# A change to a kernel

A Trainium2 kernel in raw Bass. Each change is traced through the code before it is run; then its result is given, and at the end why.

## The inputs

From the reference program:

~~~python
kernel_name = 'mk_macaron_d1_jaxref_r4_3b79d4'
_drawn_inputs = setup_inputs
def setup_inputs(seed: int=0):
    np.random.seed(seed)
    _w = jnp.asarray
    def _L0_attn_setup():
        import jax, jax.numpy as jnp
        import numpy as np
        from jax import lax
        B, T, HID, NH = (4, 512, 256, 16)
        D = HID // NH
        LN_EPS = 1e-05
        NORM_EPS = 1e-06
        key = jax.random.key(seed)
        ks = jax.random.split(key, 3)
        s = 0.02
        return {'x': jax.random.normal(ks[0], (B, T, HID), jnp.float32), 'ln_g': jnp.ones((HID,), jnp.float32), 'ln_b': jnp.zeros((HID,), jnp.float32), 'w_qkvb': jax.random.normal(ks[1], (HID, 4 * HID), jnp.float32) * s, 'b_qkvb': jnp.zeros((4 * HID,), jnp.float32), 'w_out': jax.random.normal(ks[2], (HID, HID), jnp.float32) * s, 'b_out': jnp.zeros((HID,), jnp.float32)}
    _L0_attn_in = _L0_attn_setup()
    def _L0_ffn_setup():
        import jax, jax.numpy as jnp
        import numpy as np
        D_IN, D_HID = (256, 1024)
        def _ternary(key, shape):
            return jax.random.randint(key, shape, -1, 2).astype(jnp.float32)
        def _tlin(x, w, s):
            return jnp.einsum('bsi,oi->bso', x, w) * s
        key = jax.random.key(seed)
        ks = jax.random.split(key, 12)
        inv = lambda fan: 1.0 / np.sqrt(fan).astype(np.float32)
        return {'x': jax.random.normal(ks[0], (4, 512, D_IN), dtype=jnp.float32), 'w1_w': _ternary(ks[1], (D_HID, D_IN)), 'w1_s': jax.random.uniform(ks[2], (D_HID,), dtype=jnp.float32) * inv(D_IN), 'w2_w': _ternary(ks[3], (D_HID, D_IN)), 'w2_s': jax.random.uniform(ks[4], (D_HID,), dtype=jnp.float32) * inv(D_IN), 'h1_w': _ternary(ks[5], (D_HID, D_HID)), 'h1_s': jax.random.uniform(ks[6], (D_HID,), dtype=jnp.float32) * inv(D_HID), 'h2_w': _ternary(ks[7], (D_HID, D_HID)), 'h2_s': jax.random.uniform(ks[8], (D_HID,), dtype=jnp.float32) * inv(D_HID), 'w3_w': _ternary(ks[9], (D_IN, D_HID)), 'w3_s': jax.random.uniform(ks[10], (D_IN,), dtype=jnp.float32) * inv(D_HID)}
    _L0_ffn_in = _L0_ffn_setup()
    _d = {'L0_attn_x': _L0_attn_in['x'], 'L0_attn_ln_g': _L0_attn_in['ln_g'], 'L0_attn_ln_b': _L0_attn_in['ln_b'], 'L0_attn_w_qkvb': _L0_attn_in['w_qkvb'], 'L0_attn_b_qkvb': _L0_attn_in['b_qkvb'], 'L0_attn_w_out': _L0_attn_in['w_out'], 'L0_attn_b_out': _L0_attn_in['b_out'], 'L0_ffn_w1_w': _L0_ffn_in['w1_w'], 'L0_ffn_w1_s': _L0_ffn_in['w1_s'], 'L0_ffn_w2_w': _L0_ffn_in['w2_w'], 'L0_ffn_w2_s': _L0_ffn_in['w2_s'], 'L0_ffn_h1_w': _L0_ffn_in['h1_w'], 'L0_ffn_h1_s': _L0_ffn_in['h1_s'], 'L0_ffn_h2_w': _L0_ffn_in['h2_w'], 'L0_ffn_h2_s': _L0_ffn_in['h2_s'], 'L0_ffn_w3_w': _L0_ffn_in['w3_w'], 'L0_ffn_w3_s': _L0_ffn_in['w3_s']}
    _x0 = _d['L0_attn_x']
    _d['L0_attn_x'] = jax.random.normal(jax.random.fold_in(jax.random.key(seed), 1), (4, 1024, 256), dtype=_x0.dtype)
    del _x0
    return _d
def setup_inputs(seed=0):
    import zlib
    import numpy as np
    out = dict(_drawn_inputs(seed))
    spreads = {'L0_attn_ln_g': (1.0, 0.2),
     'L0_attn_ln_b': (0.0, 0.1),
     'L0_attn_b_qkvb': (0.0, 0.1),
     'L0_attn_b_out': (0.0, 0.1)}
    factors = {}
    for name, (base, spread) in spreads.items():
        noise = np.random.default_rng([zlib.crc32(name.encode()), seed]).standard_normal(out[name].shape)
        drawn = base * np.exp(spread * noise) if base else spread * noise
        out[name] = jnp.asarray(drawn.astype(out[name].dtype))
    for name, factor in factors.items():
        out[name] = (out[name] * factor).astype(out[name].dtype)
    return out
~~~

## The kernel

This version passes the check below. Parts that the changes do not touch are left out, as marked.

~~~python
from contextlib import ExitStack
import concourse.bass as bass
from concourse import mybir
F32 = mybir.dt.float32
F16 = mybir.dt.float16
ALU = mybir.AluOpType
ACT = mybir.ActivationFunctionType
AX = mybir.AxisListType
P = 128
B, T, HID = 4, 1024, 256
NH, D = 16, 16
FF = 1024
LN_EPS = 1e-5
NORM_EPS = 1e-6
KT_IN = HID // P
KT_FF = FF // P
SLAB_T = 128
SLABS = T // SLAB_T
N = B * SLAB_T
C = 16
CH = SLAB_T // C
# ... lines 22 to 25 left out
ITEMS = GP * CH
RUNS = 2 * ITEMS
COLS = KT_IN * N
HALVES = 2
HCH = CH // HALVES
HRUNS = RUNS // HALVES
RING = 4
PAR = {}
for _name, _n in (("w1_s", KT_FF), ("w2_s", KT_FF), ("h1_s", KT_FF), ("h2_s", KT_FF), ("w3_s", KT_IN),
                  ("ln_g", KT_IN), ("ln_b", KT_IN), ("b_qkvb", 4 * KT_IN), ("b_out", KT_IN)):
    PAR[_name] = (sum(n for _, n in PAR.values()), _n)
NPAR = sum(n for _, n in PAR.values())
W_AT = {}
for _name, _n in (("w1", KT_IN * FF), ("w2", KT_IN * FF), ("h1", KT_FF * FF), ("h2", KT_FF * FF), ("w3", KT_FF * HID)):
    W_AT[_name] = (sum(n for _, n in W_AT.values()), _n)
W_COLS = sum(n for _, n in W_AT.values())
# ... lines 42 to 44 left out
W_DONE = {name: -(-(at + n) // W_PIECE) for name, (at, n) in W_AT.items()}
KK = [(t, t) for t in range(1, C)]
QK = [(t, t + 1) for t in range(C)]
KK_AT = [HRUNS * t * (t - 1) // 2 for t in range(C + 1)]
DOTS = HALVES * (len(KK) + len(QK))
DOT_KK = [h * len(KK) for h in range(HALVES)]
DOT_QK = [HALVES * len(KK) + h * len(QK) for h in range(HALVES)]
SPLITS = DOT_QK[1] - DOT_KK[1]
PAIR_BUFFERS, HALF_BUFFERS = 4, 3
L2, L3, LO = 2 * KT_FF, 2 * KT_FF + 4 * KT_FF, 2 * KT_FF + 8 * KT_FF
SLOTS = LO + KT_FF
FFN_BANKS = 4
FFN_S, FFN_V = 4 * KT_FF, KT_IN
FFN_U = FFN_S + FFN_V
# ... lines 59 to 65 left out
CHUNK_STEPS = 1 + 2 * (C - 1)
ATT_STEPS = STEP_KNORM + CH * CHUNK_STEPS + 1
TICKS = 2 * SLOTS
ACT_LAG, POOL_LAG = 2, 3
E_PROJ = [2, 3, 4, 5, 8, 9, 10, 11]
E_NORM, E_KROOT = 7, 10
# ... lines 72 to 98 stand in the diff
    return ATT_USES[:j + 1].count(who)
def dots_beside(c):
    if 1 <= c < HCH:
        return range(DOT_KK[1] + 5 * (c - 1), DOT_KK[1] + 5 * c)
    if c >= HCH:
        return range(DOT_QK[0] + 4 * (c - HCH), DOT_QK[0] + 4 * (c - HCH) + 4)
# ... lines 105 to 108 left out
DOT_TICK = {DOT_KK[0] + i: E_RETR[0] + 2 + 2 * i // 3 for i in range(len(KK))}
for _c in range(CH):
    DOT_TICK.update({q: E_RETR[_c] + 3 + 3 * i // 2 for i, q in enumerate(dots_beside(_c))})
DOT_TICK.update({DOT_QK[1] + i: E_STATE[-1] + 2 + i for i in range(len(QK))})
U_DOT, U_RETR = {}, {}
for _e in range(TICKS):
    for _c in range(CH):
        if _e == E_RETR[_c]:
            U_RETR[_c] = U_SCAN + len(U_DOT) + len(U_RETR)
    for _q in [q for q, e in DOT_TICK.items() if e == _e]:
        U_DOT[_q] = U_SCAN + len(U_DOT) + len(U_RETR)
U_OUT = U_SCAN + DOTS + CH
# ... lines 121 to 123 left out
def is_split(q):
    return DOT_KK[1] <= q < DOT_QK[1]
def dots_at(tick, split=None):
    return [q for q, e in DOT_TICK.items() if e == tick and split in (None, is_split(q))]
def dot(q):
    if q < DOT_QK[0]:
        h, j = divmod(q, len(KK))
        return (False, h) + KK[j]
    h, j = divmod(q - DOT_QK[0], len(QK))
    return (True, h) + QK[j]
def build(nc, x, w, wqkvb, wout, par, out):
    with ExitStack() as ctx:
# ... lines 136 to 154 left out
        X = sb("X", [P, RING, KT_IN, N])
        xc = sb("xc", [P, KT_IN, N])
        xn = sb("xn", [P, KT_IN, N])
        roots = sb("roots", [P, 2, N])
        feature_sum = roots[:, 1, :]
        xn_hi = sb("xn_hi", [P, KT_IN, N], F16)
        xn_lo = sb("xn_lo", [P, KT_IN, N], F16)
        gate = sb("gate", [P, 2, N])
# ... lines 163 to 190 left out
        x_loaded, par_loaded, att_w_loaded, w_staged, stored = (sem(n) for n in (
            "x_loaded", "par_loaded", "att_w_loaded", "w_staged", "stored"))
        masks_step, masks_ready, side_ready, consts_ready, u_zeroed, w_ready = (sem(n) for n in (
            "masks_step", "masks_ready", "side_ready", "consts_ready", "u_zeroed", "w_ready"))
        ln_summed, ln_filled, ln_read, ln_squared, ln_sq_summed, ln_inverted, ln_rooted, ln_normed = (sem(n) for n in (
            "ln_summed", "ln_filled", "ln_read", "ln_squared", "ln_sq_summed", "ln_inverted", "ln_rooted", "ln_normed"))
        ln_hi, ln_lo = sem("ln_hi"), sem("ln_lo")
        ffn_filled, ffn_read, ffn_added = sem("ffn_filled"), sem("ffn_read"), sem("ffn_added")
# ... lines 199 to 210 left out
        def weight(name, k, m):
            at, n = W_AT[name]
            width = HID if name == "w3" else FF
            a = at + k * width + m * P
            return w_sb[:, a:a + P]
        def slab(s):
            return X[:, bass.ds(s % RING, 1), :, :].rearrange("p s k n -> p (s k) n")
# ... lines 218 to 221 left out
        def at_chunk(ap, c):
            return ap.rearrange("p (g c b t) -> p g c b t", c=CH, b=2, t=C)[:, :, c, :, :]
# ... lines 224 to 230 left out
        def retr(c):
            return att_bank[U_RETR[c] % ATT_BANKS][:, 0:GB * 2 * C].rearrange("p (g w) -> p g w", w=2 * C)
        u_view = u_ps.rearrange("p (g n t) -> p g n t", n=4, t=C)[:, :, 0::3, :]
        def ffn_ps(off, j):
            return ffn_bank[(off + j) % FFN_BANKS][:, :]
        def pair(buf, q):
# ... lines 237 to 275 stand in the diff
        def by_itself(call, job, second, ln, ffn, lag=0):
            whole_norm(job, ln)
            for k in range(SLOTS):
                if second:
                    for part in [p for p, e in LN_SECOND.items() if e == k]:
                        ln(part, second)
                if k >= lag:
                    ffn(call, k - lag)
        @block.sync
        def _(sp):
            def load(s, slot):
                sp.dma_start(X[:, bass.ds(slot, 1), :, :], x[:, bass.ds(s, 1), :, :]).then_inc(x_loaded, 16)
            def store(s, slot):
                sp.dma_start(out[:, bass.ds(s, 1), :, :], X[:, bass.ds(slot, 1), :, :]).then_inc(stored, 16)
            def stage_piece(i):
                if i >= W_STAGES:
                    sp.wait_ge(w_ready, i - W_STAGES + 1)
                a = i % W_STAGES * W_PIECE
                sp.dma_start(stage[:, a:a + W_PIECE], w[:, i * W_PIECE:(i + 1) * W_PIECE]).then_inc(w_staged, 16)
                sp.wait_ge(w_staged, 16 * (i + 1))
            sp.dma_start(par_sb[:, :], par).then_inc(par_loaded, 16)
            load(0, 0)
            sp.wait_ge(x_loaded, 16)
            for i in range(W_PIECES):
                stage_piece(i)
                if i == 2:
                    load(1, 1)
            sp.dma_start(wqkvb_sb[:, :, :], wqkvb).then_inc(att_w_loaded, 16)
            sp.dma_start(wout_sb[:, :, :], wout).then_inc(att_w_loaded, 16)
# ... lines 305 to 319 stand in the diff
            pool.memset(average[:, :], 1.0 / HID).then_inc(masks_ready, 1)
            pool.memset(head_ones[:, :], 1.0).then_inc(masks_step, 1)
            pool.wait_ge(masks_step, 1)
            view = head_ones[:, :].rearrange("p (h i) -> p h i", i=D)
            pool.affine_select(out=view, in_=view, compare_op=ALU.is_ge, fill=0.0, base=0,
                               pattern=[[-D, HP], [0, D]], channel_multiplier=1).then_inc(masks_step, 1)
# ... lines 326 to 329 left out
            pool.wait_ge(side_ready, 5)
            def ln(part, job):
                i, s, kind, n, _ = job
                if part == "sum":
                    if kind == "ffn1":
                        pool.wait_ge(x_loaded, s * 16 + 16)
# ... lines 336 to 349 stand in the diff
                if part == "low" and kind == "att":
# ... lines 351 to 357 stand in the diff
                pool.wait_ge(hid_hi_ready, n * UNITS + (u + 1))
                pool.tensor_tensor(hid_lo[layer % 2][:, m, :], hid[:, u % 3, :], hid_hi[layer % 2][:, m, :],
                                   ALU.subtract).then_inc(hid_lo_ready, 1)
            def ffn(call, k):
                n, _, _ = call
                if k < L2 and k % 2:
                    m = k // 2
                    pool.wait_ge(ffn_read, n * FFN_S + (2 * m + 2))
                    pool.tensor_tensor(hid[:, m % 3, :], hid[:, m % 3, :], gate[:, m % 2, :], ALU.mult).then_inc(hid_mixed, 1)
                    if m >= 1:
                        low(n, m - 1)
                elif k == L2:
                    low(n, KT_FF - 1)
                elif L2 <= k < LO and k % 8 == 7:
                    u = KT_FF + (k - L2) // 8 * 2
                    low(n, u)
                    low(n, u + 1)
            def make_pairs(s, q):
# ... lines 376 to 378 left out
                if q >= PAIR_BUFFERS:
                    if is_split(q - PAIR_BUFFERS):
                        pool.wait_ge(pairs_ready, s * DOTS + (q - PAIR_BUFFERS + 1))
# ... lines 382 to 390 left out
            def make_kz(s, c):
                if c >= 1:
                    pool.wait_ge(dstate_ready, s * CH + c)
                pool.wait_ge(k_turned, s * CH + (c + 1))
# ... lines 395 to 399 left out
            def attention(s, e):
                for q in dots_at(e + LOW_LEAD, True):
                    low_pairs(s, q)
                for split, lead in PAIR_LEAD.items():
                    for q in dots_at(e + lead, split):
                        make_pairs(s, q)
                for c in range(CH):
                    if e == E_RETR[c] + 6:
# ... lines 408 to 416 stand in the diff
            act.mul(w3_half[:, :], par_sb[:, PAR["w3_s"][0]:PAR["w3_s"][0] + KT_IN], 0.5).then_inc(consts_ready, 1)
            act.mul(ln_gain[:, :], par_sb[:, PAR["ln_g"][0]:PAR["ln_g"][0] + KT_IN],
                    (1.0 + LN_EPS) ** -0.5).then_inc(consts_ready, 1)
            act.wait_ge(consts_ready, 2)
            def ln(part, job):
# ... lines 422 to 429 stand in the diff
                    act.activation(r, r, ACT.Sqrt).then_inc(ln_rooted, 1)
                if part == "y_root" and kind == "att":
                    act.wait_ge(y_inverted, s * 1 + 1)
                    act.activation(roots[:, 0, :], roots[:, 0, :], ACT.Sqrt).then_inc(y_rooted, 1)
                if part == "apply":
                    act.wait_ge(ln_normed, i * 1 + 1)
                    if kind == "att":
                        for k in range(KT_IN):
                            act.activation(xn[:, k, :], xn[:, k, :], ACT.Identity, scale=ln_gain[:, k:k + 1],
                                           bias=p("ln_b", k)).then_inc(att_normed, 1)
                    else:
                        act.copy(xn_hi[:, :, :], xn[:, :, :]).then_inc(ln_hi, 1)
# ... lines 442 to 446 left out
            def ffn(call, k):
                n, off, _ = call
                if k < L2:
                    m = k // 2
                    act.wait_ge(ffn_filled, n * FFN_U + (k + 1))
                    if k % 2 == 0:
                        if m >= 2:
                            act.wait_ge(hid_mixed, n * KT_FF + (m - 1))
                        act.activation(gate[:, m % 2, :], ffn_ps(off, k), ACT.Silu, scale=p("w1_s", m)).then_inc(ffn_read, 1)
                    else:
                        if m >= 3:
                            act.wait_ge(hid_lo_ready, n * UNITS + (m - 2))
                        act.activation(hid[:, m % 3, :], ffn_ps(off, k), ACT.Copy, scale=p("w2_s", m)).then_inc(ffn_read, 1)
                        if m >= 1:
                            high(n, m - 1)
                elif k == L2:
                    high(n, KT_FF - 1)
                elif L2 <= k < LO and k % 8 == 7:
                    u = KT_FF + (k - L2) // 8 * 2
                    for i in range(2):
                        j = KT_FF + u + i
                        layer, m = divmod(u + i, KT_FF)
                        act.wait_ge(ffn_filled, n * FFN_U + (j + 1))
                        act.wait_ge(hid_lo_ready, n * UNITS + (u + i - 2))
                        act.activation(hid[:, (u + i) % 3, :], ffn_ps(off, j), ACT.Gelu,
                                       scale=p(("h1_s", "h2_s")[layer - 1], m)).then_inc(ffn_read, 1)
                    for i in range(2):
                        act.wait_ge(ffn_read, n * FFN_S + (KT_FF + u + i + 1))
                        high(n, u + i)
            def project(s, i):
                j, use = PROJ[i], U_PROJ[i]
                which, g = divmod(j, KT_IN)
                cols = slice(g * N, (g + 1) * N)
                ps = att_bank[use % ATT_BANKS][:, :]
                dest = (KQ[:, 1, cols], k_raw[:, cols], V[:, cols], beta[:, cols])[which]
                act.wait_ge(att_filled, s * ATT_U + (use + 1))
                if which == 1:
                    act.activation(k_sq[:, cols], ps, ACT.Square, bias=p("b_qkvb", j))
                act.activation(dest, ps, ACT.Sigmoid if which == 3 else ACT.Identity, bias=p("b_qkvb", j)).then_inc(att_read_s, 1)
# ... lines 486 to 490 left out
            def attention(s, e):
# ... lines 492 to 496 left out
                if e == E_KROOT:
                    act.wait_ge(att_step, s * ATT_STEPS + STEP_KNORM)
                    act.activation(k_sq[:, :], k_sq[:, :], ACT.Sqrt).then_inc(k_rooted, 1)
                for c in range(CH):
                    if e == E_RETR[c] + 2:
                        act.wait_ge(resid_taken, s * CH + (c + 1))
# ... lines 503 to 511 stand in the diff
            of_head = head_ones[:, :].rearrange("p (q b w) -> p q b w", b=2, w=D)[:, :, :, 0]
            nc.vector.tensor_reduce(quad_ones[:, :], of_head, AX.X, ALU.add).then_inc(side_ready, 1)
            nc.vector.tensor_reduce(side_ones[:, :], of_head.rearrange("p q b -> p b q"), AX.X, ALU.add).then_inc(side_ready, 1)
            nc.vector.tensor_scalar(head_minus[:, :], head_ones[:, :], -1.0, None, ALU.mult).then_inc(side_ready, 1)
            nc.vector.tensor_copy(head_ones16[:, :], head_ones[:, :]).then_inc(side_ready, 1)
            nc.vector.tensor_scalar(head_minus16[:, :], head_ones[:, :], -1.0, None, ALU.mult).then_inc(side_ready, 1)
# ... lines 518 to 524 left out
            def ln_center(job):
                i, s, _, _, ys = job
                if not is_zero(ys):
                    dve.wait_ge(y_added, ys * 1)
                dve.wait_ge(ln_filled, i * 2 + 1)
                nc.vector.tensor_tensor(xc[:, :, :], slab(s), both(ln_bank[:, :]), ALU.subtract).then_inc(ln_read, 1)
            def ln_offset(job):
                i, s, kind, _, _ = job
                dve.wait_ge(ln_filled, i * 2 + 2)
                if kind == "att":
                    nc.vector.tensor_scalar(roots[:, 1, :], ln_bank[:, :], LN_EPS * LN_EPS / (1 + LN_EPS), None, ALU.add).then_inc(att_offset, 1)
                nc.vector.tensor_scalar(roots[:, 0, :], ln_bank[:, :], LN_EPS, None, ALU.add).then_inc(ln_read, 1)
            def ln_recip(job, quarter=None):
                i, s, kind, _, _ = job
                if not quarter:
                    if kind == "att":
# ... lines 541 to 543 left out
                r = roots[:, 1 if kind == "att" else 0, :]
                if quarter is not None:
# ... lines 546 to 549 left out
            def ln_invert(job):
                ln_offset(job)
                ln_recip(job)
            def ln_part(job, part):
                if isinstance(part, str):
                    dict(center=ln_center, offset=ln_offset, invert=ln_invert, norm=ln_norm)[part](job)
                else:
                    ln_recip(job, part)
            def ln_norm(job):
                i, s, kind, _, ys = job
                dve.wait_ge(ln_rooted, i * 1 + 1)
                if not is_zero(ys):
                    dve.wait_ge(att_read_s, ys * AS - CH)
                r = roots[:, 1 if kind == "att" else 0, :]
                nc.vector.tensor_tensor(xn[:, :, :], xc[:, :, :], both(r), ALU.mult).then_inc(ln_normed, 1)
                if kind == "att":
                    dve.wait_ge(ln_read, i * 2 + 2)
                    nc.vector.reciprocal(roots[:, 0, :], roots[:, 0, :]).then_inc(y_inverted, 1)
            def ffn_out(call):
                n, off, s = call
                xs = slab(s)
                for m in range(KT_IN):
                    j = FFN_S + m
                    dve.wait_ge(ffn_filled, n * FFN_U + (j + 1))
                    nc.vector.scalar_tensor_tensor(xs[:, m, :], ffn_ps(off, j), w3_half[:, m:m + 1],
                                                   xs[:, m, :], ALU.mult, ALU.add).then_inc(ffn_added, 1)
# ... lines 576 to 590 left out
            def take_dots(s, q):
                of_q, h, t, w = dot(q)
                ps = packed(use(s, U_DOT[q])[:, 0:HRUNS * w], w)
                if not of_q:
                    nc.vector.tensor_tensor(packed(NK[:, h, KK_AT[t]:KK_AT[t + 1]], w), ps,
                                            half(beta[:, :], h)[:, :, :, t:t + 1].to_broadcast([P, GP, 2 * HCH, w]),
                                            ALU.mult).then_inc(att_read_v, 1)
                    return
                buf = half(V[:, :], 0)[:, :, :, 0:w] if q % 2 else packed(qk_u[:, 0:HRUNS * w], w)
                nc.vector.tensor_tensor(buf, ps, half(U[:, :], h)[:, :, :, 0:w], ALU.mult).then_inc(att_read_v, 1)
                dve.wait_ge(att_read_v, s * AV + reads("V", U_DOT[q]))
                summed = nc.vector.tensor_reduce(half(O_in[:, :], h)[:, :, :, t], buf, AX.X, ALU.add)
                if q == DOTS - 1:
                    summed.then_inc(att_step, 1)
            def chunk(s, c, beside, call, job):
# ... lines 606 to 617 left out
                if c >= 2:
                    dve.wait_ge(kz_ready, s * CH + (c - 1))
                nc.vector.transpose(KTr[:, c % 2, :, :], at_chunk(KQ[:, 0, :], c).rearrange("p g b t -> p g (b t)")).then_inc(k_turned, 1)
                resid = retr(c)[:, :, 0:C]
                dve.wait_ge(att_filled, s * ATT_U + (U_RETR[c] + 1))
                nc.vector.tensor_tensor(four(resid), at_chunk(V[:, :], c), four(resid), ALU.subtract).then_inc(resid_ready, 1)
                dve.wait_ge(resid_ready, s * CH + (c + 1))
                heads = terms[:, :, :, 0].rearrange("p t g -> p g t")
                nc.vector.tensor_tensor(four(heads), four(resid), at_chunk(beta[:, :], c), ALU.mult).then_inc(resid_taken, 1)
                dve.wait_ge(resid_taken, s * CH + (c + 1))
                step(nc.vector.tensor_copy(u_view[:, :, :, 0], four(terms[:, 0, :, 0:1])[:, :, :, 0]))
                for t in range(1, C):
                    if c == 0:
                        take_dots(s, DOT_KK[0] + t - 1)
                        dve.wait_ge(att_read_v, s * AV + reads("V", U_DOT[DOT_KK[0] + t - 1]))
                    last_step()
# ... lines 634 to 642 stand in the diff
                last_step()
                nc.vector.transpose(Uz[:, :, :, :].rearrange("p g b w -> p (g b w)"), u_ps).then_inc(u_ready, 1)
                for q in dots:
                    take_dots(s, q)
                beside("d")
                dve.wait_ge(dstate_ready, s * CH + (c + 1))
                nc.vector.tensor_tensor(state_bd[:, :, :].rearrange("p g (q w) -> p g q w", w=32),
                                        state_ps.rearrange("p (g w) -> p g w", w=32).unsqueeze(2).to_broadcast([P, GB, QUADS, 32]),
                                        head_ones[:, :].rearrange("p (q w) -> p q w", w=32).unsqueeze(1).to_broadcast([P, GB, QUADS, 32]),
                                        ALU.mult).then_inc(state_ready, 1)
# ... lines 653 to 661 stand in the diff
                if att_job:
                    ln_invert(att_job)
                xs = slab(s)
                for m in range(KT_IN):
# ... lines 666 to 671 stand in the diff
                ln_center(job)
                ln_invert(job)
                ln_norm(job)
                if second:
                    for i in range(W_PIECES):
                        convert(i)
                    ln_center(second)
# ... lines 679 to 711 stand in the diff
                i = job[0]
                if part == "mean":
                    pe.wait_ge(ln_summed, i * 1 + 1)
                    if not is_zero(i):
                        pe.wait_ge(ln_read, i * 2)
                if part == "var":
                    pe.wait_ge(ln_sq_summed, i * 1 + 1)
                if part in ("mean", "var"):
                    nc.tensor.matmul(ln_bank[:, :], average[:, :], feature_sum, start=True, stop=True).then_inc(ln_filled, 1)
            def bank_free(call, j):
                n, _, _ = call
# ... lines 723 to 725 left out
                elif not is_zero(n):
                    if i + FFN_V >= 0:
                        pe.wait_ge(ffn_added, n * FFN_V + (i + 1))
                    else:
                        pe.wait_ge(ffn_read, n * FFN_S + (i + FFN_V + 1))
            def ffn(call, k, starting=False):
                n, off, _ = call
# ... lines 733 to 735 left out
                if k < L2:
# ... lines 737 to 740 left out
                    bank_free(call, k)
                    name = "w2" if up else "w1"
                    for kk in range(KT_IN):
                        for part, v in enumerate((xn_hi, xn_lo)):
                            mm = nc.tensor.matmul(ffn_ps(off, k), weight(name, kk, m), v[:, kk, :],
                                                  start=kk == 0 and part == 0, stop=kk == KT_IN - 1 and part == 1)
# ... lines 747 to 750 left out
                if kk == 0:
                    if pair == 0:
                        loaded(name)
                    for i in range(2):
                        bank_free(call, 2 * KT_FF + layer * KT_FF + 2 * pair + i)
                if pair == 0:
                    pe.wait_ge(hid_lo_ready, n * UNITS + (layer * KT_FF + kk + 1))
                for i in range(2):
                    j = 2 * KT_FF + layer * KT_FF + 2 * pair + i
                    for part, v in enumerate((hid_hi[layer % 2], hid_lo[layer % 2])):
                        mm = nc.tensor.matmul(ffn_ps(off, j), weight(name, kk, 2 * pair + i), v[:, kk, :],
                                              start=kk == 0 and part == 0, stop=kk == KT_FF - 1 and part == 1)
# ... lines 763 to 774 left out
            def project(s, i):
                ps, j = att_use(s, U_PROJ[i]), PROJ[i]
                for k in range(KT_IN):
                    mm = nc.tensor.matmul(ps[:, :], wqkvb_sb[:, k, j * P:(j + 1) * P], xn[:, k, :], start=k == 0, stop=k == KT_IN - 1)
                mm.then_inc(att_filled, 1)
            def dots(s, q):
                pe.wait_ge(pairs_ready, s * DOTS + (q + 1))
# ... lines 782 to 789 left out
            def retrieve(s, c):
                if c == 0:
                    pe.wait_ge(k_ready, s * KT_IN + KT_IN)
                pe.wait_ge(state_ready, s * CH + (c + 1))
                ps = att_use(s, U_RETR[c])
                for g in range(GB):
                    cols = KQ[:, :, :].rearrange("p w (i n) -> p w i n", n=32)[:, :, (g // 2) * CH + c, (g % 2) * C:(g % 2 + 1) * C]
                    mm = nc.tensor.matmul(ps[:, g * 2 * C:(g + 1) * 2 * C], state_bd[:, g, :], cols, start=True, stop=True)
                mm.then_inc(att_filled, 1)
            def update(s, c):
                pe.wait_ge(kz_ready, s * CH + (c + 1))
                pe.wait_ge(u_ready, s * CH + (c + 1))
# ... lines 802 to 805 left out
            def att_out(s):
                pe.wait_ge(o_ready, s * 1 + 1)
                for m in range(KT_IN):
                    ps = att_use(s, U_OUT + m)
                    for k in range(KT_IN):
                        mm = nc.tensor.matmul(ps[:, :], wout_sb[:, k, m * P:(m + 1) * P], O[:, k * N:(k + 1) * N], start=k == 0, stop=k == KT_IN - 1)
                    mm.then_inc(att_filled, 1)
            def attention(s, e):
# ... lines 814 to 823 left out
                for c in range(CH):
                    if e == E_RETR[c]:
                        retrieve(s, c)
                    if e == E_STATE[c]:
                        update(s, c)
                for q in dots_at(e):
                    dots(s, q)
                if e == E_OUT:
# ... lines 832 to 847 stand in the diff
    from concourse.bass_utils import run_bass_kernel_spmd
    def of(name):
        return np.asarray(inputs["L0_" + name])
    def rows(a):
        return np.ascontiguousarray(a.reshape(-1, P, a.shape[-1]).transpose(1, 0, 2))
    x = of("attn_x").reshape(2, 2, SLABS, CH, C, KT_IN, P)
    x = np.ascontiguousarray(x.transpose(6, 2, 5, 0, 3, 1, 4)).reshape(P, SLABS, KT_IN, N)
# ... lines 855 to 864 left out
    args = [nc.dram_tensor(f"in_{n}", list(a.shape), F32, kind="ExternalInput").ap() for n, a in arrays.items()]
    out = nc.dram_tensor("out", list(x.shape), F32, kind="ExternalOutput").ap()
    build(nc, *args, out)
    r = run_bass_kernel_spmd(nc, [{f"in_{n}": a for n, a in arrays.items()}], core_ids=[0])
    y = np.asarray(r.results[0]["out"]).reshape(P, SLABS, KT_IN, 2, CH, 2, C)
    return np.ascontiguousarray(y.transpose(3, 5, 1, 4, 6, 2, 0)).reshape(B, T, HID)
~~~

## The check

Each version is built for the chip and then run in the instruction-level simulator with its race detector on. The run must end, and the outputs must be finite and agree with the reference within bounds. A version can fail by a data race, a semaphore race, a deadlock, NaN or inf, wrong values, a read of memory that it has not written, or a refusal by the build. The simulator fills memory that was never written with NaN and refuses most reads of bytes that still belong to an earlier tile.

## Change 1, to the kernel above

~~~diff
--- before.py
+++ after.py
@@ -72,27 +72,66 @@
 E_RETR = [14] + [29 + 16 * c for c in range(CH - 1)]
 E_STATE = [E_RETR[0] + 13] + [e + 14 for e in E_RETR[1:]]
 E_OUT = 160
-LN_B = dict(sum=11, mean=12, square=15, sq_sum=16, var=19, root=25, apply=45, low=47)
-LN_NEXT = dict(sum=50, mean=53, square=61, sq_sum=62, var=65, root=109, apply=125, low=127)
 LN_ATT = dict(sum=129, mean=131, square=142, sq_sum=143, var=146, root=164, apply=168, y_root=172, low=174)
 LN_ATT_FIRST = dict(sum=-18, mean=-15, square=-13, sq_sum=-11, var=-9, root=-4, apply=-2, y_root=4, low=8)
-LN_LAST = dict(sum=0, mean=2, square=4, sq_sum=5, var=6, root=8, apply=13, low=13)
 LN_SECOND = dict(sum=46, mean=48, square=50, sq_sum=51, var=54, root=60, apply=70, y_root=75, low=80)
 QUARTERS = 4
-SOLVE_B = {8: "offset", 9: 0, 10: 1, 11: 2, 12: 3}
-BESIDE_B = {(1, "d"): "norm"}
-BESIDE_NEXT = {(2, "d"): "center", (3, "d"): "offset", (3, "r"): 0, (4, "d"): 1, (4, "r"): 2, (5, "d"): 3, (6, "d"): "norm"}
-BESIDE_ATT = {(7, "d"): "center"}
-OUT_CHUNK, OUT_STEP = 4, 15
-BOTH, ONE_FIRST, ONE_LAST = (TICKS, 0, 1, 1), (SLOTS, -18, 20, 18), (SLOTS, 0, 1, 17)
-def ticks_of(slot, kind):
-    slots, start, head_slots, head_ticks = kind
+def ln_ticks(c):
+    at = E_STATE[c] if c >= 0 else 13
+    return dict(sum=at - (9 if c >= 0 else 2), mean=at - (6 if c >= 0 else 1), square=at + 2, sq_sum=at + 3, var=at + 6,
+                root=at + (15 if c >= 0 else 12), apply=at + (20 if c >= 0 else 32), low=at + (22 if c >= 0 else 34))
+SOLVE_LN = {8: "offset", 9: 0, 10: 1, 11: 2, 12: 3}
+FFN_ORDER = [(1, 0), (1, 1), (1, 2), (1, 3), (2, 0), (2, 1), (1, 4), (2, 2), (1, 5), (2, 3), (1, 6), (1, 7), (2, 4), (2, 5), (2, 6), (2, 7)]
+CALLS = [(n, n % 2 * 2, s) for n, (_, s) in enumerate(FFN_ORDER)]
+CALL_OF = {which: n for n, which in enumerate(FFN_ORDER)}
+BOUNDS = [0, 154, 308, 458, 616, 774, 924, 1078, 1232]
+LN_OF_FFN = [{(1, 2): 2, (1, 3): 5}, {(2, 0): 2}, {(2, 1): -1, (1, 4): 4}, {(2, 2): 0, (1, 5): 5}, {(2, 3): 1, (1, 6): 5},
+             {(1, 7): 2}, {(2, 4): -1, (2, 5): 3}, {(2, 6): 0}]
+JOBS, JOB_AT = [], []
+def add_job(which, slab):
+    atts = sum(j[2] == "att" for j in JOBS)
+    kind = "att" if which == 0 else f"ffn{which}"
+    JOBS.append((len(JOBS), slab, kind, CALL_OF.get((which, slab)), atts))
+    return JOBS[-1]
+JOB_HEAD = [add_job(1, 0), add_job(1, 1)]
+for _s in range(SLABS):
+    JOB_AT.append([])
+    if _s == 0:
+        JOB_AT[_s].append((add_job(0, 0), None, LN_ATT_FIRST))
+    for _which, _c in LN_OF_FFN[_s].items():
+        JOB_AT[_s].append((add_job(*_which), _c, ln_ticks(_c)))
+    if _s < SLABS - 1:
+        JOB_AT[_s].append((add_job(0, _s + 1), CH, LN_ATT))
+JOB_TAIL = add_job(2, SLABS - 1)
+FIRST_TICK, FIRST_SLOTS = -18, 20
+def ticks_of(s, g):
+    k, slots = g - BOUNDS[s], BOUNDS[s + 1] - BOUNDS[s]
+    first = FIRST_SLOTS if s == 0 else 0
     def upto(x):
-        if x <= head_slots:
-            return start + x * head_ticks // head_slots
-        rest = TICKS - start - head_ticks
-        return start + head_ticks + (x - head_slots) * rest // (slots - head_slots)
-    return range(upto(slot), upto(slot + 1))
+        if x <= first:
+            return FIRST_TICK + x * -FIRST_TICK // first if first else 0
+        return (x - first) * TICKS // (slots - first)
+    return range(upto(k), upto(k + 1))
+def ends_in(s):
+    found = []
+    for n in range(1, len(CALLS) - 1):
+        last = n * SLOTS - 1
+        if BOUNDS[s] <= last < BOUNDS[s + 1]:
+            found.append((CALLS[n], ticks_of(s, last)[-1]))
+    return found
+def out_at(s):
+    found = {}
+    for call, tick in ends_in(s):
+        where = ("end", max(0, min(tick - E_STATE[-1] - 1, len(QK)))) if tick <= E_OUT else "end"
+        for c in reversed(range(CH)):
+            if tick <= (E_RETR[c + 1] - 1 if c < CH - 1 else E_STATE[c]):
+                where = (c, "r")
+            if tick <= E_STATE[c] - 1:
+                where = (c, "d")
+            if tick <= E_RETR[c] + 7:
+                where = (c, 11)
+        found[where] = call
+    return found
 def is_zero(v):
     return isinstance(v, int) and v == 0
 def reads(who, j):
@@ -237,39 +276,21 @@
             w = dot(q)[3]
             return buf[:, q % buf.shape[1], 0:HRUNS * w]
         block = ctx.enter_context(nc.Block())
-        FIRST, SECOND = (0, 0, 0), (1, 2, 1)
-        LAST2, LAST = (2 * SLABS - 2, 0, SLABS - 2), (2 * SLABS - 1, 2, SLABS - 1)
-        def calls_of(s):
-            return (s * 2, 0, s + 1), (s * 2 + 1, 2, s - 1)
-        def run(eng, alone, iteration, norm_only):
-            second = (1, 1, "ffn1", 1, 0)
-            alone(FIRST, (0, 0, "ffn1", 0, 0), second)
-            iteration(0, ONE_FIRST, SECOND, None, ((2, 0, "att", None, 0), None, (3, 2, "ffn1", 2, 1), None))
-            norm_only((4, 1, "att", None, 1))
-            with eng.Fori(1, SLABS - 2) as s:
-                a, b = calls_of(s)
-                iteration(s, BOTH, a, b, (None, (s * 3 + 2, s - 1, "ffn2", b[0], s + 1), (s * 3 + 3, s + 2, "ffn1", s * 2 + 2, s + 1),
-                                          (s * 3 + 4, s + 1, "att", None, s + 1)))
-            s = SLABS - 2
-            a, b = calls_of(s)
-            iteration(s, BOTH, a, b, (None, (s * 3 + 2, s - 1, "ffn2", b[0], s + 1), None, (s * 3 + 3, s + 1, "att", None, s + 1)))
-            iteration(s + 1, ONE_LAST, None, LAST2, (None, (s * 3 + 4, s, "ffn2", LAST2[0], s + 2), None, None))
-            alone(LAST, (s * 3 + 5, s + 1, "ffn2", LAST[0], s + 2), None)
-        def squares(job):
-            ys = job[4]
-            return gate if isinstance(ys, int) and ys == SLABS else xn
-        def in_order(s, kind, a, b, jobs, attention, ln, ffn, lag=0):
-            calls = [c for c in (a, b) if c]
-            for slot in range(kind[0]):
-                for tick in ticks_of(slot, kind):
-                    for job, at in zip(jobs, (LN_ATT_FIRST, LN_B if a else LN_LAST, LN_NEXT, LN_ATT)):
-                        if job:
-                            for part in [p for p, e in at.items() if e == tick]:
-                                ln(part, job)
+        def run(alone, iteration):
+            alone(CALLS[0], JOB_HEAD[0], JOB_HEAD[1])
+            for s in range(SLABS):
+                iteration(s)
+            alone(CALLS[-1], JOB_TAIL, None)
+        def in_order(s, attention, ln, ffn, lag=0):
+            for g in range(BOUNDS[s], BOUNDS[s + 1]):
+                for tick in ticks_of(s, g):
+                    for job, _, at in JOB_AT[s]:
+                        for part in [p for p, e in at.items() if e == tick]:
+                            ln(part, job)
                     attention(s, tick)
-                k = slot - lag
+                k = g - lag
                 if k >= 0:
-                    ffn(calls[k // SLOTS], k % SLOTS)
+                    ffn(CALLS[1 + k // SLOTS], k % SLOTS)
         def whole_norm(job, ln):
             for part in LN_SECOND:
                 ln(part, job)
@@ -305,15 +326,13 @@
             for s in range(2, RING):
                 sp.wait_ge(x_loaded, 16 * s)
                 load(s, s)
-            with sp.Fori(0, SLABS - RING) as s:
-                sp.wait_ge(ffn_added, (s * 2 + 4) * FFN_V)
+            for s in range(SLABS):
+                sp.wait_ge(ffn_added, (CALL_OF[2, s] + 1) * FFN_V)
                 store(s, s % RING)
-                sp.wait_ge(stored, (s + 1) * 16)
-                sp.wait_ge(x_loaded, s * 16 + 16 * RING)
-                load(s + RING, s % RING)
-            for s in range(SLABS - RING, SLABS):
-                sp.wait_ge(ffn_added, ((2 * s + 3 if s < SLABS - 2 else SLABS + s) + 1) * FFN_V)
-                store(s, s % RING)
+                if s + RING < SLABS:
+                    sp.wait_ge(stored, (s + 1) * 16)
+                    sp.wait_ge(x_loaded, s * 16 + 16 * RING)
+                    load(s + RING, s % RING)
             sp.wait_ge(stored, 16 * SLABS)
         @block.gpsimd
         def _(pool):
@@ -336,14 +355,13 @@
                     elif kind == "ffn2":
                         pool.wait_ge(att_read_v, (s + 1) * AV)
                     else:
-                        pool.wait_ge(ffn_added, (s + 1) * FFN_V if isinstance(s, int) and s < 2 else (s * 2 - 1) * FFN_V)
+                        pool.wait_ge(ffn_added, (CALL_OF[1, s] + 1) * FFN_V)
                     if not is_zero(i):
                         pool.wait_ge(ln_normed, i * 1)
                     pool.tensor_tensor(feature_sum.unsqueeze(1), slab(s)[:, 0:1, :], slab(s)[:, 1:2, :], ALU.add).then_inc(ln_summed, 1)
                 if part == "sq_sum":
                     pool.wait_ge(ln_squared, i * 1 + 1)
-                    sq = squares(job)
-                    pool.tensor_tensor(feature_sum, sq[:, 0, :], sq[:, 1, :], ALU.add).then_inc(ln_sq_summed, 1)
+                    pool.tensor_tensor(feature_sum, xn[:, 0, :], xn[:, 1, :], ALU.add).then_inc(ln_sq_summed, 1)
                 if part == "low" and kind != "att":
                     pool.wait_ge(ln_hi, n * 1 + 1)
                     pool.tensor_tensor(xn_lo[:, :, :], xn[:, :, :], xn_hi[:, :, :], ALU.subtract).then_inc(ln_lo, 1)
@@ -351,7 +369,7 @@
                     pool.wait_ge(y_rooted, s * 1 + 1)
                     pool.tensor_tensor(xc[:, :, :], xc[:, :, :], both(roots[:, 0, :]), ALU.mult).then_inc(y_scaled, 1)
                     pool.wait_ge(y_scaled, s * 1 + 1)
-                    resid = slab(s + RING)
+                    resid = slab(s)
                     pool.tensor_tensor(resid, resid, xc[:, :, :], ALU.add).then_inc(y_added, 1)
             def low(n, u):
                 layer, m = divmod(u, KT_FF)
@@ -408,9 +426,9 @@
                         make_kz(s, c)
             def alone(call, job, second):
                 by_itself(call, job, second, ln, ffn, POOL_LAG)
-            def iteration(s, kind, a, b, jobs):
-                in_order(s, kind, a, b, jobs, attention, ln, ffn, POOL_LAG)
-            run(pool, alone, iteration, lambda job: whole_norm(job, ln))
+            def iteration(s):
+                in_order(s, attention, ln, ffn, POOL_LAG)
+            run(alone, iteration)
         @block.scalar
         def _(act):
             act.wait_ge(par_loaded, 16)
@@ -422,8 +440,7 @@
                 i, s, kind, _, _ = job
                 if part == "square":
                     act.wait_ge(ln_read, i * 2 + 1)
-                    sq = squares(job)
-                    act.activation(sq[:, :, :], xc[:, :, :], ACT.Square).then_inc(ln_squared, 1)
+                    act.activation(xn[:, :, :], xc[:, :, :], ACT.Square).then_inc(ln_squared, 1)
                 if part == "root":
                     act.wait_ge(ln_inverted, i * 1 + 1)
                     r = roots[:, 1 if kind == "att" else 0, :]
@@ -503,9 +520,9 @@
                         act.copy(at_chunk(O[:, :], c), four(retr(c)[:, :, C:2 * C])).then_inc(att_read_s, 1)
             def alone(call, job, second):
                 by_itself(call, job, second, ln, ffn, ACT_LAG)
-            def iteration(s, kind, a, b, jobs):
-                in_order(s, kind, a, b, jobs, attention, ln, ffn, ACT_LAG)
-            run(act, alone, iteration, lambda job: whole_norm(job, ln))
+            def iteration(s):
+                in_order(s, attention, ln, ffn, ACT_LAG)
+            run(alone, iteration)
         @block.vector
         def _(dve):
             dve.wait_ge(masks_ready, 2)
@@ -634,9 +651,9 @@
                     step(nc.vector.tensor_tensor(four(terms[:, t, :, 1:t + 1]), nk_row(t, c), u_view[:, :, :, 0:t], ALU.mult))
                     last_step()
                     step(nc.vector.tensor_reduce(u_view[:, :, :, t], four(terms[:, t, :, 0:t + 1]), AX.X, ALU.add))
-                    if job and t in SOLVE_B:
-                        ln_part(job, SOLVE_B[t])
-                    if call and t == OUT_STEP:
+                    if job and t in SOLVE_LN:
+                        ln_part(job, SOLVE_LN[t])
+                    if call and t == 11:
                         ffn_out(call)
                     if dots and t in TAKE_STEPS:
                         take_dots(s, dots.pop(0))
@@ -653,9 +670,12 @@
                 nc.vector.tensor_copy(at_chunk(U[:, :], c), u_view).then_inc(u_saved, 1)
                 dve.wait_ge(u_saved, s * CH + (c + 1))
                 beside("r")
-            def att_out(s, att_job):
-                for q in range(DOT_QK[1], DOTS):
-                    take_dots(s, q)
+            def att_out(s, att_job, outs):
+                for i in range(len(QK) + 1):
+                    if ("end", i) in outs:
+                        ffn_out(outs["end", i])
+                    if i < len(QK):
+                        take_dots(s, DOT_QK[1] + i)
                 dve.wait_ge(att_step, (s + 1) * ATT_STEPS)
                 dve.wait_ge(att_read_s, s * AS + AS)
                 nc.vector.tensor_tensor(O[:, :], O[:, :], O_in[:, :], ALU.add).then_inc(o_ready, 1)
@@ -666,6 +686,8 @@
                     ps = use(s, U_OUT + m)
                     nc.vector.scalar_tensor_tensor(xs[:, m, :], ps[:, :], p("b_out", m), xs[:, m, :],
                                                    ALU.add, ALU.add).then_inc(att_read_v, 1)
+                if "end" in outs:
+                    ffn_out(outs["end"])
                 if att_job:
                     ln_norm(att_job)
             def alone(call, job, second):
@@ -679,33 +701,44 @@
                     ln_invert(second)
                     ln_norm(second)
                 ffn_out(call)
-            def norm_only(job):
-                ln_center(job)
-                ln_invert(job)
-                ln_norm(job)
-            def iteration(s, kind, a, b, jobs):
-                first_att, b_job, next_job, att_job = jobs
-                if first_att:
-                    norm_only(first_att)
-                if not a:
-                    ln_center(b_job)
-                    ln_invert(b_job)
+            def iteration(s):
+                outs = out_at(s)
+                att_job = None
+                for job, c, _ in JOB_AT[s]:
+                    if c is None:
+                        ln_center(job)
+                        ln_invert(job)
+                        ln_norm(job)
+                    if c == CH:
+                        att_job = job
                 key_invert(s)
-                if not a:
-                    ln_norm(b_job)
                 key_scale(s)
-                if a and b:
-                    ln_center(b_job)
+                for job, c, _ in JOB_AT[s]:
+                    if c == -1:
+                        ln_center(job)
                 dve.wait_ge(att_read_s, s * AS + 6)
                 for c in range(CH):
+                    solving, closing = [], []
+                    for job, at, _ in JOB_AT[s]:
+                        if at == c - 1:
+                            solving.append(job)
                     def beside(gap, c=c):
-                        for job, parts in ((b_job if a else None, BESIDE_B), (next_job, BESIDE_NEXT), (att_job, BESIDE_ATT)):
-                            if job and (c, gap) in parts:
-                                ln_part(job, parts[c, gap])
-                    chunk(s, c, beside, a if c == OUT_CHUNK and b else None, b_job if c == 0 and a else None)
-                att_out(s, att_job)
-                ffn_out(b or a)
-            run(dve, alone, iteration, norm_only)
+                        if gap == "d" and (c, "d") in outs:
+                            ffn_out(outs[c, "d"])
+                        for job, at, _ in JOB_AT[s]:
+                            if at is None:
+                                continue
+                            if gap == "d" and at == c and at < CH - 1:
+                                ln_center(job)
+                            if gap == "d" and at == CH and c == CH - 1:
+                                ln_center(job)
+                            if at == c - 1 and gap == ("r" if at >= 0 else "d"):
+                                ln_norm(job)
+                        if gap == "r" and (c, "r") in outs:
+                            ffn_out(outs[c, "r"])
+                    chunk(s, c, beside, outs.get((c, 11)), solving[0] if solving else None)
+                att_out(s, att_job, outs)
+            run(alone, iteration)
         @block.tensor
         def _(pe):
             def ln(part, job):
@@ -832,16 +865,16 @@
                     att_out(s)
             def alone(call, job, second):
                 by_itself(call, job, second, ln, lambda c, k: ffn(c, k, second is not None))
-            def iteration(s, kind, a, b, jobs):
+            def iteration(s):
                 if is_zero(s):
                     pe.wait_ge(att_w_loaded, 32)
-                in_order(s, kind, a, b, jobs, attention, ln, ffn)
+                in_order(s, attention, ln, ffn)
             pe.wait_ge(masks_ready, 2)
             pe.wait_ge(side_ready, 5)
             pe.wait_ge(u_zeroed, 1)
             pe.wait_ge(state_ready, 1)
             nc.tensor.matmul(state_ps, state_bd[:, 0, :], state_bd[:, 0:2, :].rearrange("p g w -> p (g w)"), start=True, stop=True)
-            run(pe, alone, iteration, lambda job: whole_norm(job, ln))
+            run(alone, iteration)
 def kernel(**inputs):
     import numpy as np
     import concourse.bacc as bacc
~~~

### Trace

1. Hunks in order.
 - Tick tables replaced by `ln_ticks(c)`, `FFN_ORDER`, `CALLS`, `BOUNDS`, `JOBS`, `JOB_AT`, `ticks_of`, `ends_in`, `out_at`: slot-to-tick mapping, norm order, place of each `ffn_out`.
 - `run`/`in_order`: Python loops replace `Fori`; FFN slots run on a global index `g` across iterations.
 - sync: store/load loop unrolled, waiting on `ffn_added`.
 - Pool: `ffn_added` wait by `CALL_OF`; squares always in `xn`; `slab(s)` for `slab(s + RING)`.
 - ACT: the square writes `xn`.
 - DVE: `ffn_out` at t == 11, in `beside`, or in `att_out`; norms moved.
 - PE: wrappers only.

2. Constants. `KT_FF` = 8, so L2 = 16, LO = 80, SLOTS = 88, TICKS = 176. `E_RETR` = 14, 29, 45, 61, 77, 93, 109, 125; `E_STATE` = 27, 43, 59, 75, 91, 107, 123, 139. `BOUNDS` ends at 1232 = 14 × 88, so calls 1 to 14 fill the iterations, call n covering g from (n-1)·88 to n·88-1. ACT and Pool drop the last 2 or 3 slots of the last call; there k is 85 or more, and neither engine's `ffn` acts for k ≥ LO. Nothing is lost.

3. Do job order and call order agree? FFN jobs are added as (1,0), (1,1), (1,2), (1,3), (2,0), (2,1), (1,4), (2,2), (1,5), (2,3), (1,6), (1,7), (2,4), (2,5), (2,6), (2,7), which is `FFN_ORDER`. The counts `ln_hi` n+1 and `ln_normed` i+1 therefore stay in step.

4. Are `xn` and `xc` overwritten too early? The earliest FFN square inside an iteration is tick 15 (c = -1); the projections run at ticks 2 to 11, and ACT passes each `att_filled` first. `gate` was needed for the old square at tick 4; (2,6) now squares at 29. `ln_center` waits `y_added, ys*1` before `xc` is rewritten, and `ln_norm` waits `att_read_s, ys*AS - CH`. When (1,3) has `low` at 129 and the att `sum` is also at 129, `JOB_AT` order puts `low` first on Pool. These hold.

5. Is `xn_hi` rewritten while PE reads it? The first trip, call 2 in s = 0: apply at 79, and call 1's slot 15 was read by ACT at g = 17. Call 2 starts at g = 88, tick 89, after `low` at 81. A middle trip, call 5: `low` at 47 in s = 2, start at k = 44, tick 51. Call 6: apply 111, `low` 113, start at tick 154. Each sits inside its window.

6. X slots: `load(4, 0)` follows `store(0, 0)`, which waits `(CALL_OF[2, 0] + 1) * FFN_V` = 10. Call 4 ends at g = 351, s = 2, tick 50, and its `ffn_out` goes to (2, 11). The (1,4) `sum` at tick 82 waits `x_loaded` 80. That is reachable.

7. Where does each `ffn_out` land, and can DVE reach it?
 - s = 0, call 1: tick 88, (4, "d").
 - s = 1, call 2: tick 24, (0, "d"); call 3: tick 124, (6, "r").
 - s = 2, call 4: (2, 11); call 5: tick 153, ("end", 13).
 PE's third slot of the next call needs `ffn_added`. After call 2 that slot comes after tick 27, while chunk 0's last dot is at 25. After call 4 it comes after tick 54, and chunk 2's last dot is at 54. After call 5 it comes after 157, and dot 12 of the tail is at 153. No cycle in these iterations. `TAKE_STEPS` and `ATT_BANKS` are in left-out lines; at (2, 11) PE only has to reach tick 51, with dots at 48, 49 and 51.

8. s = 3, BOUNDS 458 to 616, 158 slots. Call 6 ends at g = 527, k = 69, tick 76: (3, "r"), reachable. Call 7 ends at g = 615, k = 157; `ticks_of` gives range(174, 176), last tick 175. As 175 > `E_OUT` = 160, and for c = 7 the bound `E_STATE[7]` = 139 is below 175, `where` stays "end".

9. The "end" place in `att_out`: `if "end" in outs: ffn_out(outs["end"])` stands before `if att_job: ln_norm(att_job)`. In s = 3 the att job for slab 4 exists (`_s < SLABS - 1`). So on DVE the norm of that job is queued behind call 7's `ffn_out`, which does `dve.wait_ge(ffn_filled, n * FFN_U + (j + 1))` for the two w3 outputs. The old code ran `att_out`, its `ln_norm` included, before the closing `ffn_out(b or a)`. Can call 7's w3 finish without that norm?

10. The w3 sums contract over all eight hidden tiles, units 16 to 23. Units 22 and 23 come from ACT at k == 79: `u = KT_FF + (k - L2) // 8 * 2` = 8 + 7·2 = 22, with Gelu and `high` for 22 and 23, then `low` on Pool. The PE lines for w3 are left out, but the outputs cannot be complete without these tiles.

11. When does ACT issue that slot? Call 7 starts at g = 528, so k = 79 is 607, and with `ACT_LAG` = 2 it runs at g = 609, local 151. `upto(151)` = 26576 // 158 = 168 and `upto(152)` = 26752 // 158 = 169, so that slot owns tick 168. `in_order` runs the norm parts of the tick first, then `attention`, then `ffn`. `LN_ATT` has apply = 168, so ACT meets `act.wait_ge(ln_normed, i * 1 + 1)` of the att job before the Gelu of units 22 and 23.

12. Can ACT pass that wait? `ln_normed` for this job is incremented only by DVE's `ln_norm`, behind `ffn_out`. The PSUM page of the Trainium skill states that ScalarE and VectorE queues are strict FIFO, so ACT cannot take the Gelu ahead of the wait, nor DVE the norm. The ring is: ACT apply waits for DVE norm; DVE is held in `ffn_out` on `ffn_filled`; PE waits for hidden units 22 and 23; Pool waits for ACT's `hid_hi`; ACT stands at apply. No timing opens it.

13. Do other iterations share it? In s = 7 call 14 also ends at "end", but there is no att job. In s = 4, 5 and 6 the calls end at g 703, 791, 879, 967 and 1055, none at its iteration's end. The cycle belongs to s = 3.

14. Weighing: operands, tile shapes and allocations are unchanged, so no build refusal is visible. The places walked through s = 0 to 2 show no unordered access. The cycle in s = 3 holds on every schedule, so the forecast is that the run stops with ACT at the tick-168 apply, DVE in `ffn_out` of call 7, and PE and Pool behind them.

Verdict before the run: it deadlocks (chance of passing: 4 in 100).

### Result

The version deadlocked.

~~~text
DeadlockException: Deadlock detected!
simulate(): machine quiescent with 37 timeline(s) still parked — deadlock:
  core 0 I-10099: parked on SemWait { wait: SyncWait { sync_type: semaphore, id: 121, ant_name: Some("ffn_filled"), wait_mode: sem_ge_imm, wait_value: Some(271), wait_reg: None }, receive_overhead_ns: 7 }
  core 0 I-103: parked on SemWait { wait: SyncWait { sync_type: semaphore, id: 123, ant_name: Some("ffn_added"), wait_mode: sem_ge_imm, wait_value: Some(16), wait_reg: None }, receive_overhead_ns: 0 }
  core 0 I-1679: parked on SemWait { wait: SyncWait { sync_type: semaphore, id: 125, ant_name: Some("hid_hi_ready"), wait_mode: sem_ge_imm, wait_value: Some(191), wait_reg: None }, receive_overhead_ns: 35 }
[cut]
~~~

## Trying a fix

Steps 9 to 12 found it: `ffn_filled` 271 = 7·34 + 33 is call 7's first w3 output, `hid_hi_ready` 191 = 7·24 + 23 is unit 22, and `ffn_added` 16 is `store(2)`. The att job's `ln_norm` must precede the closing `ffn_out`.

~~~diff
--- before.py
+++ after.py
@@ -687,8 +687,8 @@
                     nc.vector.scalar_tensor_tensor(xs[:, m, :], ps[:, :], p("b_out", m), xs[:, m, :],
                                                    ALU.add, ALU.add).then_inc(att_read_v, 1)
+                if att_job:
+                    ln_norm(att_job)
                 if "end" in outs:
                     ffn_out(outs["end"])
-                if att_job:
-                    ln_norm(att_job)
             def alone(call, job, second):
                 ln_center(job)
~~~

`ln_norm` needs only ACT's root at tick 164, which precedes the held Gelu, so apply at 168 opens and w3 of call 7 can finish. The next call's third slot comes after call 7's last slot and needs only that `ffn_out`, still ahead of `key_invert`. No count changes. Recounted places in s = 4 to 7 look reachable; the left-out `ATT_BANKS` and `TAKE_STEPS`, or a race the deadlock hid, remain the risk. Chance of passing: 87 in 100.

The patched version passed the check.

The run confirms the order: norm first, then call 7's `ffn_out`. The wait of ACT on `ln_normed` is not among the printed lines of the message; it follows from the code. It is a cure that gives up no slot or tick of the schedule; a chip was not tried. The forecast's "needs only ACT's root" is too narrow: `ln_norm` also waits `att_read_s` at `ys * AS - CH`, and before its reciprocal `ln_read`. Neither can hold here: `att_out` has already waited for `att_read_s` at `s * AS + AS`, and DVE itself raises `ln_read` in the `ln_invert` before. The doubts over `ATT_BANKS` and `TAKE_STEPS` rested on left-out lines. No printed line shows another place to mend.

## Why change 1 failed

The rule is from the PSUM page of the Trainium skill: ScalarE and VectorE queues are strict FIFO, so a wait holds all behind it. Before the change `att_out` with its `ln_norm` ran first, and the closing `ffn_out(b or a)` came after it. With these semaphores a chip would hang too (not run).

The trace in hindsight. The forecast was right, and by the real cause; steps 9 to 12 decided it. One clause is false, without effect on the verdict: step 14 calls the operands unchanged, but the squares of the last two norms, which `squares(job)` had put in `gate`, now go to `xn`, as step 1 says. Both are fp32, and `xn[:, :, :]` and the old `gate` operand have the same shape.

Step 7's reachability rested partly on left-out lines (`TAKE_STEPS`, `ATT_BANKS`, part of `bank_free`), and step 10 on the unprinted w3 lines of PE. The patched version, which differs only in this order, settles in the simulator the doubts about X slots, `xn` and the other `ffn_out` places.

To carry over. When a rescheduling moves a blocking consumer ahead of a producer on one in-order engine, check whether the consumer's inputs pass through another engine whose queue waits earlier for that producer, in particular for calls that end at an iteration's edge.
